# A change to a kernel

A Trainium2 kernel in raw Bass. Each change is traced through the code before it is run; then its result is given, and at the end why.

## The inputs

From the reference program:

~~~python
kernel_name = 'mk_recurrent_d1_jaxref_r4_c70a21'
~~~

The reference program's inputs, by name, type and shape:

~~~text
L0_attn_x: float32 [4, 1024, 256]
L0_attn_W_q: float32 [256, 256]
L0_attn_W_k: float32 [256, 256]
L0_attn_W_v: float32 [256, 256]
L0_attn_W_o: float32 [256, 256]
L0_ffn_wqkv: float32 [2, 256, 1536]
L0_ffn_q_scale: float32 [2, 64]
L0_ffn_k_scale: float32 [2, 64]
L0_ffn_wo: float32 [2, 512, 256]
L0_ffn_ln_g: float32 [2, 256]
L0_ffn_ln_b: float32 [2, 256]
L0_ffn_w1: float32 [2, 256, 1364]
L0_ffn_b1: float32 [2, 1364]
L0_ffn_w2: float32 [2, 682, 256]
L0_ffn_b2: float32 [2, 256]
~~~

## The kernel

This version passes the check below. Parts that the changes do not touch are left out, as marked.

~~~python
import numpy as np
import concourse.bass as bass
from concourse import mybir
from contextlib import ExitStack
F32 = mybir.dt.float32
F32R = mybir.dt.float32r
BF16 = mybir.dt.bfloat16
ALU = mybir.AluOpType
ACT = mybir.ActivationFunctionType
AX = mybir.AxisListType
P = 128
D = 256
KD = D // P
BATCH, SEQ = 4, 1024
TOK = BATCH * SEQ
TILES = TOK // P
TPB = SEQ // P
# ... lines 18 to 20 left out
CH, CD = 16, 16
GH = 4
CG = CH // GH
CS = CD ** -0.5
VW = 32
PAIRS = [(0, 0), (0, 1), (0, 2), (1, 0), (1, 1), (2, 0)]
SHIFT_ROW = len(PAIRS) * CD
SROWS = SHIFT_ROW + 2
LAYERS = 2
LH, LD = 8, 64
# ... lines 31 to 36 left out
ONE = 1
# ... lines 38 to 45 left out
def phase_project(nc, K, x, X, QKP, VA, wqk, wv):
    with ExitStack() as c:
        sb = lambda n, s, d: c.enter_context(nc.sbuf_tensor(n, s, d))
        ps = lambda n, s, d: c.enter_context(nc.psum_tensor(n, s, d))
        mine = []
        def sem(name):
            mine.append(c.enter_context(nc.semaphore(name)))
            return mine[-1]
# ... lines 54 to 70 left out
        w_loaded, w_hi, w_split = sem("p1_w_loaded"), sem("p1_w_hi"), sem("p1_w_split")
        x_loaded = [sem(f"p1_x_loaded{i}") for i in range(2)]
        stats = sem("p1_stats")
        mv_ready, ve_ready, rstd_ready = sem("p1_mv_ready"), sem("p1_ve_ready"), sem("p1_rstd_ready")
        xn_ready = sem("p1_xn_ready")
        xn_stored = [sem(f"p1_xn_stored{i}") for i in range(2)]
        t_ready, t_hi, t_lo = sem("p1_t_ready"), sem("p1_t_hi"), sem("p1_t_lo")
        q_ready, part0, rest_ready, part1, part2 = (
            sem("p1_q_ready"), sem("p1_part0"), sem("p1_rest_ready"), sem("p1_part1"), sem("p1_part2"))
        part_stored = [sem(f"p1_part_stored{i}") for i in range(2)]
        v_ready, v_copied, v_preset = sem("p1_v_ready"), sem("p1_v_copied"), sem("p1_v_preset")
        v_stored = [sem(f"p1_v_stored{i}") for i in range(2)]
# ... lines 83 to 93 left out
        def _(sp):
# ... lines 95 to 103 left out
            def rest_of(s, j, it):
# ... lines 105 to 108 left out
                sp.wait_ge(v_copied, ONE + 2 + s * 2 + 2)
                sp.dma_start(va_t[s], vaug[:, j].rearrange("p n h w -> p n (h w)")).then_inc(v_stored[j], 16)
            def step(s, j, it, final):
                store_xn(s, j, it)
                if not final and not (isinstance(s, int) and s >= SUPERS - 2):
                    sp.dma_start(xin[:, j], x_t[s + 2]).then_inc(x_loaded[j], 16)
                rest_of(s, j, it)
# ... lines 116 to 121 left out
        def _(pool):
            pool.memset(vaug[:, :, :, :, CD + 1:VW], 0.0).then_inc(v_preset, 1)
            pool.memset(vaug[:, :, :, :, CD:CD + 1], 1.0).then_inc(v_preset, 1)
            pool.sem_inc(part2, 2)
            def rstd_of(s, j):
                pool.wait_ge(mv_ready, ONE + (s + 1) * SUP)
                pool.sem_inc(K.passed, 1)
# ... lines 129 to 131 left out
            def step(s, j, it, final):
                if not final:
                    rstd_of(s + 1, 1 - j)
                for g in range(CG):
                    pool.wait_ge(part1, ONE + s * CG + g + 1)
                    pool.tensor_tensor(parts[:, g % 2, 2], rest[:, g % 2], parts[:, g % 2, 1],
                                       ALU.subtract).then_inc(part2, 1)
            steps(pool, lambda: rstd_of(0, 0), step, None)
        @block.scalar
        def _(act):
            act.wait_ge(w_loaded, ONE + 32)
            act.activation(whi[:, :, :], wst[:, :, :], ACT.Copy).then_inc(w_hi, 1)
            def hi_of(s, j):
                act.wait_ge(t_ready, ONE + s + 1)
                act.activation(thi[:, j], pT[:, :, :], ACT.Copy).then_inc(t_hi, 1)
            def step(s, j, it, final):
                if not final:
                    hi_of(s + 1, 1 - j)
                for g in range(CG):
                    u = s * CG + g
                    act.wait_ge(q_ready, ONE + u + 1)
                    act.wait_ge(part_stored[g % 2], ONE + (s * (CG // 2) + g // 2) * 16)
                    act.activation(parts[:, g % 2, 0], pQ[:, g], ACT.Copy).then_inc(part0, 1)
                    act.wait_ge(rest_ready, ONE + CG + u + 1)
                    act.activation(parts[:, g % 2, 1], rest[:, g % 2], ACT.Copy).then_inc(part1, 1)
            steps(act, lambda: hi_of(0, 0), step, None)
        @block.vector
        def _(dve):
# ... lines 160 to 163 left out
            dve.sem_inc(rest_ready, CG)
            dve.sem_inc(v_copied, 2)
            def normalise(s, j, it):
# ... lines 167 to 170 left out
                dve.sem_inc(K.passed, 1)
# ... lines 172 to 185 left out
            def step(s, j, it, final):
# ... lines 187 to 195 left out
                for v in range(2):
                    dve.wait_ge(v_ready, ONE + s * 2 + v + 1)
                    if v == 0:
                        dve.wait_ge(v_stored[j], ONE + it * 16)
                    dve.tensor_copy(vaug[:, j, 2 * v:2 * v + 2, :, 0:CD],
                                    pV[:, v].rearrange("p n (h w) -> p n h w", w=CD)).then_inc(v_copied, 1)
            steps(dve, first, step, None)
        @block.tensor
        def _(pe):
# ... lines 205 to 214 left out
            def step(s, j, it, final):
# ... lines 216 to 225 left out
                for n in range(SUP):
                    v, o = n // 2, n % 2
                    if o == 0:
                        pe.wait_ge(v_copied, ONE + s * 2 + v + 1)
                    ts = slice(n * P, (n + 1) * P)
                    terms = [(t, w, k) for k in range(KD) for t, w in ((thi, whi), (thi, wlo), (tlo, whi))]
                    for i, (t, w, k) in enumerate(terms):
                        ins = pe.matmul(pV[:, v, o], t[:, j, k, ts], w[:, k, 512:768], start=i == 0, stop=i == len(terms) - 1)
                    if o == 1:
                        ins.then_inc(v_ready, 1)
            steps(pe, first, step, None)
def phase_causal(nc, K, QKP, VA, AO):
    ITERS = BATCH * CG
# ... lines 239 to 251 stand in the diff
        return q0, (half + 1) * HALF - q0
    with ExitStack() as c:
        sb = lambda n, s, d: c.enter_context(nc.sbuf_tensor(n, s, d))
        ps = lambda n, s, d: c.enter_context(nc.psum_tensor(n, s, d))
        mine = []
# ... lines 257 to 265 stand in the diff
        nm = sb("ca_nm", [P, TPB, GH], F32)
        nms = sb("ca_nms", [P, TPB, 2, GH], BF16)
        shift = sb("ca_shift", [2 * GH, SEQ], BF16)
        pr = sb("ca_pr", [P, 2, 2, 2, 512], F32)
        ot = sb("ca_ot", [P, 2, 512], F32)
        rec = sb("ca_rec", [P, 2, SUP, GH], F32)
        att = sb("ca_att", [P, 2, SUP, GH, CD], F32)
        pS = ps("ca_pS", [P, 2, 2, 512], F32)
# ... lines 274 to 281 stand in the diff
        ot_copied, rec_done = sem("ca_ot_copied"), sem("ca_rec_done")
        att_stored = [sem(f"ca_att_stored{i}") for i in range(2)]
        va_t = VA.rearrange("(b t p) (g c) -> b g p t c", b=BATCH, p=P, g=CG)
        ao_t = AO.rearrange("(b f t p) (g c) -> b f g p t c", b=BATCH, f=2, p=P, g=CG)
        LOADS = 2 * len(PAIRS) + 1
# ... lines 287 to 297 stand in the diff
            pool.wait_ge(made, ONE + 1)
            pool.memset(mask_q[:, :], 0.0).then_inc(made, 1)
            pool.memset(mask_k[:, :], 0.0).then_inc(made, 1)
            pool.memset(mx[:, :, :, :], BIG).then_inc(made, 1)
# ... lines 302 to 307 left out
        def _(sp):
            def load(n, u):
                b, g = n // CG, n % CG
                for r, (a, k) in enumerate(PAIRS):
                    rows = slice(r * CD, (r + 1) * CD)
                    src = QKP[n].rearrange("(z h d) c s -> z c d h s", z=2, h=GH)
                    sp.dma_start(qs[rows, u], src[0, a]).then_inc(loaded[u], 16)
                    sp.dma_start(ks[rows, u], src[1, k]).then_inc(loaded[u], 16)
                sp.dma_start(va[:, u], va_t[b, g]).then_inc(loaded[u], 16)
# ... lines 317 to 344 stand in the diff
        def _(pe):
            def ring(job, n):
                pe.wait_ge(ring_free, ONE + n * RJ + job + 1)
                return pR[job % RING]
            def maxima(idx, n, u, job):
                h, i, ch = MAXJOBS[idx]
                k0 = ch * 512
                w = min((i + 1) * P - k0, 512)
                bank = ring(*job)
                diag = k0 + w == (i + 1) * P
                ins = pe.matmul(bank[:, 0:w], qs[0:SHIFT_ROW, u, h, i * P:(i + 1) * P],
                                ks[0:SHIFT_ROW, u, h, k0:k0 + w], start=True, stop=not diag)
                if diag:
                    ins = pe.matmul(bank[:, w - P:w], K.identb[:, :], mask_q[:, :], start=False, stop=True)
                ins.then_inc(ring_full, 1)
            def turn_shift(n, job):
                pe.wait_ge(split_done, ONE + n + 1)
                view = ring(*job)[0:2 * GH, :].bitcast(BF16)
                for i in range(TPB):
# ... lines 364 to 373 stand in the diff
                        diag = j * P >= half * HALF
                        ins = pe.matmul(pS[:, pair, hh, 0:w], ks[:, u, h, j * P:(j + 1) * P],
                                        qs[:, u, h, q0:q0 + w], start=True, stop=not diag)
                        if diag:
                            ins = pe.matmul(pS[:, pair, hh, 0:P], K.identb[:, :], mask_k[:, :], start=False, stop=True)
                    ins.then_inc(s_ready, 1)
            def weighted(n, u, k):
                half, j = STEPS[k]
                q0, w = span(k)
                o = q0 - half * HALF
                pe.wait_ge(p_ready, ONE + 2 + n * 2 * NSTEP + 2 * k + 2)
                if j == 0:
                    pe.wait_ge(ot_copied, ONE + n * 2 + half)
                last = j == (half + 1) * (TPB // 2) - 1
                for h in range(GH):
                    ins = pe.matmul(pO[h * VW:(h + 1) * VW, o:o + w], va[:, u, j, h * VW:(h + 1) * VW],
                                    pr[:, k % 2, h // 2, h % 2, 0:w], start=j == 0, stop=last)
                ins.then_inc(pv_done, 1)
            def turn_out(n, half, job):
                pe.wait_ge(ot_copied, ONE + n * 2 + half + 1)
                bank = ring(*job)
                for t in range(SUP):
                    ins = pe.transpose(bank[:, t * P:(t + 1) * P], ot[:, half, t * P:(t + 1) * P], K.ident[:, :])
                ins.then_inc(ring_full, 1)
            def first():
                pe.wait_ge(loaded[0], ONE + LOADS * 16)
# ... lines 400 to 433 stand in the diff
                        act.wait_ge(s_ready, ONE + n * 2 * NSTEP + 2 * k + pair + 1)
# ... lines 435 to 448 stand in the diff
            def take_max(idx, job):
                h, i, ch = MAXJOBS[idx]
                w = min((i + 1) * P - ch * 512, 512)
                jb, n = job
                dve.wait_ge(ring_full, ONE + n * RJ + jb + 1)
                dve.tensor_reduce(mx[:, i, h, ch:ch + 1], pR[jb % RING][:, 0:w], AX.X, ALU.max,
                                  negate=True).then_inc(ring_free, 1)
            def split(n, jobs_before):
                dve.wait_ge(ring_free, ONE + RING + jobs_before)
                dve.tensor_tensor(nm[:, :, :], mx[:, :, :, 0], mx[:, :, :, 1], ALU.min).then_inc(min_done, 1)
                dve.wait_ge(min_done, ONE + n + 1)
                dve.tensor_copy(nms[:, :, 0], nm[:, :, :]).then_inc(hi_done, 1)
                dve.wait_ge(hi_done, ONE + n + 1)
                dve.tensor_tensor(nms[:, :, 1], nm[:, :, :], nms[:, :, 0], ALU.subtract).then_inc(split_done, 1)
            def take_shift(job):
                jb, m = job
                dve.wait_ge(ring_full, ONE + m * RJ + jb + 1)
                dve.tensor_copy(shift[:, :], pR[jb % RING][0:2 * GH, :].bitcast(BF16)).then_inc(ring_free, 1)
            def take_out(n, half, job):
                jb, m = job
                dve.wait_ge(ring_full, ONE + m * RJ + jb + 1)
                v = pR[jb % RING][:, :].rearrange("p (t h c) -> p t h c", t=SUP, h=GH)
                dve.reciprocal(rec[:, half], v[:, :, :, CD]).then_inc(rec_done, 1)
                dve.wait_ge(rec_done, ONE + n * 2 + half + 1)
                dve.wait_ge(att_stored[half], ONE + n * 16)
                dve.tensor_tensor(att[:, half], v[:, :, :, 0:CD],
                                  rec[:, half, :, :, None].broadcast_to([P, SUP, GH, CD]),
                                  ALU.mult).then_inc(ring_free, 1)
            def first():
                for idx in range(NJ):
# ... lines 479 to 506 stand in the diff
     tc, tsn, rr, qkn, v, kt, qz, nmax, sums, rsum, pe_, pn, pt, oth, otl, x1, pX, pS) = W.tensors
    qkv_st, qkv_hi, qkv_lo = W.weights
    base, masks = K.base, K.masks
    S = W.sems
    g0 = layer * NW
    def steps(e, step):
        with e.Fori(0, NW // 4 - 1) as it:
# ... lines 514 to 521 left out
    with nc.Block() as block:
        @block.sync
        def _(sp):
            sp.dma_start(qkv_st[:, :, :], wqkv[layer].rearrange("(k p) n -> p k n", p=P)).then_inc(S["w_loaded"], 16)
            sp.dma_start(wo_st[:, :, :], wo[layer].rearrange("(k p) n -> p k n", p=P)).then_inc(S["w_loaded"], 16)
            for i, src in enumerate((q_scale, k_scale)):
                for r in range(2):
                    row = src[layer]
                    for hf in range(2):
                        o = (hf ^ r) * (LD // 2)
                        sp.dma_start(scales[:, 2 * i + r, hf * (LD // 2):(hf + 1) * (LD // 2)],
                                     row[o:o + LD // 2][None, :].broadcast_to([P, LD // 2])).then_inc(S["w_loaded"], 16)
            def load(w, j, it):
                r0 = stage_row(2 * layer, w)
                sp.dma_start(xt[:, j], X[bass.ds(r0, P), :]).then_inc(S["x_loaded"][j], 16)
                sp.dma_start(hs[:, j], X[bass.ds(r0 - 1, P), P:D]).then_inc(S["x_loaded"][j], 16)
            for w in range(4):
                load(w, w, 0)
            def step(w, j, it):
                sp.wait_ge(S["x1_ready"], ONE + 2 + g0 + w + 1)
                sp.dma_start(X[bass.ds(stage_row(2 * layer + 1, w), P), :], x1[:, j % 2])\
                  .then_inc(S["x1_stored"][j % 2], 16)
                nxt = ahead(w, j, it, 4)
                if nxt:
                    load(*nxt)
# ... lines 547 to 549 left out
            sp.sem_inc(K.passed, 1)
        @block.gpsimd
        def _(pool):
            def squares(w, j, it):
                pool.wait_ge(S["k_copied"], ONE + g0 + w + 1)
                pool.wait_ge(S["ss_ready"], ONE + g0 + w)
                pool.tensor_tensor(sq[:, :], qk[:, j % 2], qk[:, j % 2], ALU.mult).then_inc(S["sq_ready"], 1)
            def rotated(w, j, it):
                pool.wait_ge(S["added"], ONE + g0 + w)
                t = w % TPB
                for z in range(2):
                    src = qk[:, j % 2, z * INNER:(z + 1) * INNER].rearrange("p (h f d) -> p h f d", f=2, d=LD // 2)
                    dst = tsn[:, z * INNER:(z + 1) * INNER].rearrange("p (h f d) -> p h f d", f=2, d=LD // 2)
                    s = tab[:, t, 2 * z + 1].rearrange("p (f d) -> p f d", f=2)[:, None].broadcast_to([P, LH, 2, LD // 2])
                    pool.tensor_tensor(dst, src[:, :, ::-1, :], s, ALU.mult).then_inc(S["ts_ready"], 1)
                pool.wait_ge(S["ss_ready"], ONE + g0 + w + 1)
                pool.sem_inc(K.passed, 1)
# ... lines 567 to 579 stand in the diff
                    rotated(*nxt)
            pool.memset(qz[:, :, :], 0.0).then_inc(S["cleared"], 1)
            pool.memset(kt[:, :, 1], 0.0).then_inc(S["cleared"], 1)
            pool.memset(v[:, 3], 0.0).then_inc(S["cleared"], 1)
            pool.wait_ge(S["tab_ready"], ONE + layer + 1)
# ... lines 585 to 591 stand in the diff
        def _(act):
            act.wait_ge(S["w_loaded"], ONE + (layer + 1) * 10 * 16)
            act.activation(qkv_hi[:, :, :], qkv_st[:, :, :], ACT.Copy).then_inc(S["w_hi"], 1)
            act.activation(wo_hi[:, :, :], wo_st[:, :, :], ACT.Copy).then_inc(S["w_hi"], 1)
            def turned(w, j, it):
                act.wait_ge(S["t_ready"], ONE + g0 + w + 1)
                act.activation(thi[:, j % 2], pX[:, 0, 0:D].rearrange("p (k t) -> p k t", k=KD), ACT.Copy)\
                   .then_inc(S["t_hi"], 1)
            def copy_q(w, j, it):
                act.wait_ge(S["q_ready"], ONE + g0 + w + 1)
                act.activation(qk[:, j % 2, 0:INNER], pX[:, 1], ACT.Copy).then_inc(S["q_copied"], 1)
            def copy_k(w, j, it):
                act.wait_ge(S["k_ready"], ONE + g0 + w + 1)
                act.activation(qk[:, j % 2, INNER:2 * INNER], pX[:, 2], ACT.Copy).then_inc(S["k_copied"], 1)
            def exps(w, j, it, hf):
                act.wait_ge(S["max_ready"], ONE + 2 * (g0 + w) + hf + 1)
                for h in range(4 * hf, 4 * hf + 4):
                    ins = act.activation(pe_[:, h], pS[:, h // 2, h % 2], ACT.Exp, bias=nmax[:, h:h + 1],
                                         accum_out=sums[:, h:h + 1])
                ins.then_inc(S["exp_done"], 1)
            def copy_p(w, j, it, ch):
                act.wait_ge(S["pt_ready"], ONE + 4 * (g0 + w) + ch + 1)
                act.activation(pt[:, ch], pX[:, (0, 1, 3, 0)[ch]], ACT.Copy).then_inc(S["pt_even"], 1)
            def copy_kt(w, j, it):
# ... lines 616 to 626 stand in the diff
                a1 = ahead(w, j, it, 1)
                a3 = ahead(w, j, it, 3)
                exps(w, j, it, 0)
                if a2:
                    copy_q(*a2)
# ... lines 632 to 643 stand in the diff
        @block.vector
        def _(dve):
            dve.wait_ge(S["w_hi"], ONE + 2 * layer + 2)
            dve.tensor_tensor(qkv_lo[:, :, :], qkv_st[:, :, :], qkv_hi[:, :, :].bitcast(F32), ALU.subtract)\
               .then_inc(S["w_split"], 1)
            dve.tensor_tensor(wo_lo[:, :, :], wo_st[:, :, :], wo_hi[:, :, :].bitcast(F32), ALU.subtract)\
               .then_inc(S["w_split"], 1)
            dve.tensor_tensor(tab[:, :, :, :].rearrange("p t f d -> p t (f d)"),
                              base[:, :, :, :].rearrange("p t f d -> p t (f d)"),
                              scales[:, :, :].rearrange("p f d -> p (f d)")[:, None, :].broadcast_to([P, TPB, 4 * LD]),
                              ALU.mult).then_inc(S["tab_ready"], 1)
            def lo_of(w, j, it):
# ... lines 656 to 664 stand in the diff
                t = w % TPB
                c = tab[:, t].rearrange("p (z f) d -> p z f d", z=2)[:, :, 0][:, :, None, :].broadcast_to([P, 2, LH, LD])
                dve.tensor_tensor(tc[:, :].rearrange("p (z h d) -> p z h d", z=2, h=LH),
                                  qk[:, j % 2].rearrange("p (z h d) -> p z h d", z=2, h=LH), c, ALU.mult)\
                   .then_inc(S["tc_ready"], 1)
            def sum_squares(w, j, it):
                dve.wait_ge(S["sq_ready"], ONE + g0 + w + 1)
                dve.wait_ge(S["ssc_ready"], ONE + g0 + w)
                dve.tensor_reduce(ss[:, j % 2], sq[:, :].rearrange("p (h d) -> p h d", d=LD), AX.X, ALU.add)\
# ... lines 674 to 679 left out
            def unit(w, j, it):
                dve.wait_ge(S["added"], ONE + g0 + w + 1)
                dve.wait_ge(S["rs_ready"], ONE + g0 + w + 1)
                dve.tensor_tensor(qkn[:, :].rearrange("p (h d) -> p h d", d=LD),
# ... lines 684 to 703 stand in the diff
            def lo_out(w, j, it):
                dve.wait_ge(S["ot_hi"], ONE + g0 + w + 1)
                dve.tensor_tensor(otl[:, :], pX[:, 2], oth[:, :].bitcast(F32), ALU.subtract).then_inc(S["ot_lo"], 1)
            def residual(w, j, it):
                dve.wait_ge(S["wo_ready"], ONE + g0 + w + 1)
                dve.wait_ge(S["x1_stored"][j % 2], ONE + (layer * (NW // 2) + (w // 2)) * 16)
                dve.tensor_tensor(x1[:, j % 2], pX[:, 0, 0:D], xt[:, j], ALU.add).then_inc(S["x1_ready"], 1)
# ... lines 711 to 741 stand in the diff
                    add(*a2)
                if a1:
                    maxima(*a1, 0)
                if a3:
                    lo_of(*a3)
                if a1:
                    maxima(*a1, 1)
            steps(dve, step)
        @block.tensor
        def _(pe):
            def turn_h(w, j, it):
# ... lines 753 to 756 left out
                pe.transpose(pX[:, 0, P:D], hs[:, j], K.ident[:, :]).then_inc(S["t_ready"], 1)
            def project(w, j, it):
                pe.wait_ge(S["t_lo"], ONE + g0 + w + 1)
                for z in range(3):
# ... lines 761 to 766 left out
                    else:
                        pe.wait_ge(S["qt_copied"], ONE + g0 + w)
                        pe.wait_ge(S["v_copied"], ONE + g0 + w)
# ... lines 770 to 774 left out
                    ins.then_inc((S["q_ready"], S["k_ready"], S["v_ready"])[z], 1)
            def turn_p(w, j, it, ch, bank):
                pe.wait_ge(S["pn_ready"], ONE + 2 * (g0 + w) + ch // 2 + 1)
# ... lines 778 to 782 left out
            def values(w, j, it, ch):
# ... lines 784 to 795 left out
            def attend(w, j, it):
# ... lines 797 to 805 left out
                pe.wait_ge(S["v_copied"], ONE + g0 + last)
                pe.wait_ge(S["qt_copied"], ONE + 1 + g0 + w + 1)
# ... lines 808 to 812 left out
            def turn_qk(w, j, it):
# ... lines 814 to 820 left out
                pe.wait_ge(S["v_copied"], ONE + g0 + last)
                for ch in range(4):
                    ins = pe.transpose(pX[:, 3, ch * P:(ch + 1) * P], qkn[:, ch * P:(ch + 1) * P], K.ident[:, :])
                ins.then_inc(S["qt_ready"], 1)
# ... lines 825 to 831 left out
            def score(w, j, it, hf):
                if hf == 0:
                    pe.wait_ge(S["kt_copied"], ONE + 1 + g0 + w + 1)
                    pe.wait_ge(S["qt_copied"], ONE + 1 + g0 + w + 1)
                pe.wait_ge(S["exp_done"], ONE + 2 * (g0 + w) + hf + 1)
                kind = it % 2 if j == 0 else (2 if j % 2 else 1)
# ... lines 838 to 845 left out
            pe.wait_ge(S["cleared"], ONE + 3 * layer + 3)
# ... lines 847 to 853 left out
            def step(w, j, it):
                a1, a2, a3 = (ahead(w, j, it, n) for n in (1, 2, 3))
# ... lines 856 to 868 left out
def phase_feed(nc, K, W, F, layer, X, ln_g, ln_b, w1, b1, w2, b2):
# ... lines 870 to 876 left out
    S = F.sems
    g0 = layer * NS
# ... lines 879 to 888 left out
    with nc.Block() as block:
        @block.sync
        def _(sp):
            def load(dst, src, columns=False):
                sp.dma_start(dst, src, allow_slow_non_contiguous=columns).then_inc(S["w_loaded"], 16)
# ... lines 894 to 899 left out
            sp.wait_ge(S["cleared"], ONE + 3 * layer + 3)
# ... lines 901 to 915 left out
            def store(s, j):
                sp.wait_ge(S["x2_ready"], ONE + 2 + SUP * (g0 + s + 1))
                sp.dma_start(X[bass.ds(row(2 * layer + 2, s), N), :].rearrange("(n p) d -> p n d", p=P), x2[:, j])\
                  .then_inc(S["x2_stored"][j], 16)
# ... lines 920 to 925 left out
            def step(s, j, it):
                if within(s, 2) is not None:
                    sp.wait_ge(S["hn_ready"], ONE + g0 + s + 1)
                    load_h(s + 2, j)
                store(s - 1, 1 - j)
                if within(s, 1) is not None:
                    sp.wait_ge(S["xb_ready"], ONE + g0 + s)
                    load_x(s + 1, 1 - j)
# ... lines 934 to 936 left out
            sp.sem_inc(K.passed, 1)
        @block.gpsimd
        def _(pool):
            pool.memset(w1_st[:, :, HA + HID:2 * HA], 0.0).then_inc(S["cleared"], 1)
            pool.memset(w2_st[:, HC - 1], 0.0).then_inc(S["cleared"], 1)
            pool.memset(b1g[:, :], 0.0).then_inc(S["cleared"], 1)
            def rstd_of(s, j):
                pool.wait_ge(S["mv_ready"], ONE + (g0 + s + 1) * SUP)
                pool.sem_inc(K.passed, 1)
# ... lines 946 to 953 left out
            def split(s, j, ch):
                u = (g0 + s) * HC + ch
                pool.wait_ge(S["act_ready"], ONE + 2 + u + 1)
                pool.sem_inc(K.passed, 1)
                pool.tensor_scalar(ahi[:, j, ch], af[:, ch % 2], 1.0, None, ALU.mult).then_inc(S["a_hi"], 1)
                pool.wait_ge(S["a_hi"], ONE + u + 1)
                pool.tensor_tensor(alo[:, j, ch], af[:, ch % 2], ahi[:, j, ch].bitcast(F32), ALU.subtract)\
                    .then_inc(S["a_lo"], 1)
# ... lines 962 to 970 left out
            def step(s, j, it):
                if within(s, 0) is not None:
                    body(s, j, it)
# ... lines 974 to 978 left out
        def _(act):
            act.wait_ge(S["w_loaded"], ONE + (layer + 1) * 10 * 16)
            act.wait_ge(S["cleared"], ONE + 3 * layer + 3)
            act.activation(w1_hi[:, :, :], w1_st[:, :, :], ACT.Copy).then_inc(S["w_hi"], 1)
            act.activation(w2_hi[:, :, :], w2_st[:, :, :], ACT.Copy).then_inc(S["w_hi"], 1)
            def turned(s, j):
# ... lines 985 to 990 left out
                act.activation(thi[:, j], hf[:, :, :], ACT.Copy).then_inc(S["t_hi"], 1)
# ... lines 992 to 1001 left out
            def step(s, j, it):
                if within(s, 1) is not None:
                    turned(s + 1, 1 - j)
                if within(s, 0) is not None:
                    gelus(s, j)
            steps(act, step)
        @block.vector
        def _(dve):
# ... lines 1010 to 1014 left out
            def normalise(s, j, it):
# ... lines 1016 to 1019 left out
                dve.sem_inc(K.passed, 1)
# ... lines 1021 to 1027 left out
            def lo_of(s, j):
                dve.wait_ge(S["t_hi"], ONE + g0 + s + 1)
                dve.tensor_tensor(tlo[:, j], hf[:, :, :], thi[:, j].bitcast(F32), ALU.subtract).then_inc(S["t_lo"], 1)
            def gated(s, j, ch):
# ... lines 1032 to 1034 left out
                dve.scalar_tensor_tensor(af[:, ch % 2], pH[:, ch % 2, 0], b1a[:, ch:ch + 1], gl[:, ch % 2],
                                         ALU.add, ALU.mult).then_inc(S["act_ready"], 1)
# ... lines 1037 to 1052 left out
            def step(s, j, it):
                if within(s, 1) is not None:
                    lo_of(s + 1, 1 - j)
                if within(s, 0) is not None:
                    body(s, j, it)
                residual(s - 1, 1 - j, it - 1 + j)
            steps(dve, step)
        @block.tensor
        def _(pe):
# ... lines 1062 to 1094 left out
            def step(s, j, it):
                if within(s, 1) is not None:
                    turn(s + 1, 1 - j)
                if within(s, 0) is not None:
                    up(s, j)
                down(s - 1, 1 - j)
            steps(pe, step)
def phase_output(nc, K, AO, X, x, wo, out):
    with ExitStack() as c:
        sb = lambda n, s, d: c.enter_context(nc.sbuf_tensor(n, s, d))
        ps = lambda n, s, d: c.enter_context(nc.psum_tensor(n, s, d))
        mine = []
        def sem(name):
            mine.append(c.enter_context(nc.semaphore(name)))
            return mine[-1]
# ... lines 1110 to 1122 left out
        w_loaded, w_hi, w_split = sem("p3_w_loaded"), sem("p3_w_hi"), sem("p3_w_split")
        a_loaded = [sem(f"p3_a_loaded{i}") for i in range(2)]
        f_loaded = [sem(f"p3_f_loaded{i}") for i in range(2)]
        stored = [sem(f"p3_stored{i}") for i in range(2)]
        t_ready, t_hi, t_lo = sem("p3_t_ready"), sem("p3_t_hi"), sem("p3_t_lo")
        o_ready, prod_ready, gate_ready, res_ready = (
            sem("p3_o_ready"), sem("p3_prod_ready"), sem("p3_gate_ready"), sem("p3_res_ready"))
# ... lines 1130 to 1138 left out
        def _(sp):
            sp.dma_start(wst[:, :, :], wo.rearrange("(k p) n -> p k n", p=P)).then_inc(w_loaded, 16)
            def load(s, j):
                sp.dma_start(a[:, j], tiles(AO)[s]).then_inc(a_loaded[j], 16)
                r0 = 2 * LAYERS * ST_ROWS + s * SUP * P + s // 2 + 1
                sp.dma_start(f[:, j], X[bass.ds(r0, SUP * P), :].rearrange("(n p) d -> p n d", p=P))\
                  .then_inc(f_loaded[j], 16)
                sp.dma_start(xi[:, j], tiles(x)[s]).then_inc(f_loaded[j], 16)
            load(0, 0)
            load(1, 1)
            def step(s, j, it, more):
                sp.wait_ge(res_ready, ONE + s + 1)
                sp.dma_start(tiles(out)[s], res[:, j]).then_inc(stored[j], 16)
                if not (isinstance(s, int) and s + 2 >= SUPERS):
                    load(s + 2, j)
# ... lines 1154 to 1157 left out
        def _(act):
            act.wait_ge(w_loaded, ONE + 16)
            act.activation(whi[:, :, :], wst[:, :, :], ACT.Copy).then_inc(w_hi, 1)
            def hi_of(s, j):
                act.wait_ge(t_ready, ONE + s + 1)
                act.activation(thi[:, j], pT[:, :, :], ACT.Copy).then_inc(t_hi, 1)
            hi_of(0, 0)
            def step(s, j, it, more):
                if more:
                    hi_of(s + 1, 1 - j)
                act.wait_ge(f_loaded[j], ONE + (it + 1) * 32)
                act.activation(gate[:, j], f[:, j], ACT.Silu).then_inc(gate_ready, 1)
            steps(act, step)
        @block.vector
        def _(dve):
# ... lines 1173 to 1179 left out
            dve.sem_inc(prod_ready, 2)
            def step(s, j, it, more):
                if more:
                    lo_of(s + 1, 1 - j)
                dve.wait_ge(gate_ready, ONE + s + 1)
                for v in range(2):
                    dve.wait_ge(o_ready, ONE + 2 * s + v + 1)
                    dve.tensor_tensor(prod[:, j, 2 * v:2 * v + 2], pO[:, v], gate[:, j, 2 * v:2 * v + 2],
                                      ALU.mult).then_inc(prod_ready, 1)
                dve.wait_ge(prod_ready, ONE + 2 + 2 * s + 2)
                dve.wait_ge(stored[j], ONE + it * 16)
                dve.tensor_tensor(res[:, j], prod[:, j], xi[:, j], ALU.add).then_inc(res_ready, 1)
            steps(dve, step)
        @block.tensor
        def _(pe):
# ... lines 1195 to 1222 left out
def start_at_one(e, sems):
    for s in sems:
        for x in (s if isinstance(s, list) else [s]):
            e.sem_inc(x, ONE)
# ... lines 1227 to 1229 left out
    sb = lambda n, s, d: c.enter_context(nc.sbuf_tensor("w_" + n, s, d))
# ... lines 1231 to 1244 left out
        ps("pX", [P, 4, 512], F32), ps("pS", [P, 4, 2, 2 * P], F32))
def feed_tensors(nc, c, F):
    sb = lambda n, s, d: c.enter_context(nc.sbuf_tensor("f_" + n, s, d))
# ... lines 1248 to 1259 left out
def program(nc, x, wqk, wv, woc, wqkv, wo, q_scale, k_scale, ln_g, ln_b, w1, b1, w2, b2, tables, out):
    with ExitStack() as c:
        sb = lambda n, s, d: c.enter_context(nc.sbuf_tensor(n, s, d))
# ... lines 1263 to 1266 left out
        K = Named()
        K.passed = c.enter_context(nc.semaphore("passed"))
        K.ident = sb("ident", [P, P], F32)
        K.identb = sb("identb", [P, P], BF16)
        K.mhalf = sb("mhalf", [P, 2 * LH], F32)
        K.zeros = sb("zeros", [(2 * LAYERS + 1) * BATCH, D], F32)
        K.masks = sb("masks", [P, 3, 4 * P], BF16)
        K.base = sb("base", [P, TPB, 4, LD], F32)
# ... lines 1275 to 1286 left out
        with nc.Block() as block:
            @block.gpsimd
            def _(pool):
# ... lines 1290 to 1311 left out
            def _(dve):
# ... lines 1313 to 1318 left out
            def _(sp):
# ... lines 1320 to 1339 left out
def rotary_tables():
    f = np.float32
    half = np.arange(0, LD, 2, dtype=f)
# ... lines 1343 to 1346 left out
    scale = base[None, :] ** ((t - SEQ // 2) / f(P // 2))[:, None]
# ... lines 1348 to 1372 left out
~~~

## The check

Each version is built for the chip and then run in the instruction-level simulator with its race detector on. The run must end, and the outputs must be finite and agree with the reference within bounds. A version can fail by a data race, a semaphore race, a deadlock, NaN or inf, wrong values, a read of memory that it has not written, or a refusal by the build. The simulator fills memory that was never written with NaN and refuses most reads of bytes that still belong to an earlier tile.

## Change 1, to the kernel above

~~~diff
--- before.py
+++ after.py
@@ -239,13 +239,34 @@
     RING = 3
     MAXJOBS = [(h, i, ch) for i in range(TPB) for h in range(GH) for ch in range(1 + i // 4)]
     NJ = len(MAXJOBS)
-    PER = 5
+    FIRST = 3
+    PER = [2, 4, 5, 5, 5, 6, 6, 6, 6, 0, 0, 0]
     STEPS = [(0, j) for j in range(TPB // 2)] + [(1, j) for j in range(TPB)]
     NSTEP = len(STEPS)
-    SHIFT_STEP = 10
+    SHIFT_STEP = 9
+    LATE_STEP = 1
     OUT_STEP = 5
     RJ = NJ + 3
     HALF = SEQ // 2
+    SLOTS = 3
+    LOOPS = (ITERS - 2) // SLOTS
+    def plan(started, more):
+        at, chunk, index = {}, 0, NJ if started else NJ + 1
+        for k in range(-1, NSTEP):
+            todo = []
+            if more:
+                for _ in range(FIRST if k < 0 else PER[k]):
+                    todo.append(("max", chunk))
+                    chunk += 1
+                if k == SHIFT_STEP:
+                    todo.append(("shift", 0))
+            if k == LATE_STEP and started:
+                todo.append(("out", 1))
+            if k == OUT_STEP:
+                todo.append(("out", 0))
+            at[k] = [(index + i, *t) for i, t in enumerate(todo)]
+            index += len(todo)
+        return at, index
     def span(k):
         half, j = STEPS[k]
         q0 = max(half * HALF, j * P)
@@ -257,9 +278,9 @@
         def sem(name):
             mine.append(c.enter_context(nc.semaphore(name)))
             return mine[-1]
-        qs = sb("ca_qs", [SROWS, 2, GH, SEQ], BF16)
-        ks = sb("ca_ks", [SROWS, 2, GH, SEQ], BF16)
-        va = sb("ca_va", [P, 2, TPB, GH * VW], F32)
+        qs = sb("ca_qs", [SROWS, SLOTS, GH, SEQ], BF16)
+        ks = sb("ca_ks", [SROWS, SLOTS, GH, SEQ], BF16)
+        va = sb("ca_va", [P, SLOTS, TPB, GH * VW], F32)
         mask_q = sb("ca_mask_q", [P, P], BF16)
         mask_k = sb("ca_mask_k", [P, P], BF16)
         mx = sb("ca_mx", [P, TPB, GH, 2], F32)
@@ -274,8 +295,8 @@
         pR = [ps(f"ca_pR{i}", [P, 512], F32) for i in range(RING)]
         pO = ps("ca_pO", [P, 512], F32)
         made = sem("ca_made")
-        loaded = [sem(f"ca_loaded{i}") for i in range(2)]
-        shifted = [sem(f"ca_shifted{i}") for i in range(2)]
+        loaded = [sem(f"ca_loaded{i}") for i in range(SLOTS)]
+        shifted = [sem(f"ca_shifted{i}") for i in range(SLOTS)]
         ring_full, ring_free = sem("ca_ring_full"), sem("ca_ring_free")
         min_done, hi_done, split_done = sem("ca_min_done"), sem("ca_hi_done"), sem("ca_split_done")
         s_ready, p_ready, pv_done = sem("ca_s_ready"), sem("ca_p_ready"), sem("ca_pv_done")
@@ -287,11 +308,12 @@
         block = c.enter_context(nc.Block())
         def run(e, first, step):
             first()
-            with e.Fori(0, ITERS // 2 - 1) as it:
-                for u in range(2):
-                    step(it * 2 + u, u, it, True)
-            step(ITERS - 2, 0, ITERS // 2 - 1, True)
-            step(ITERS - 1, 1, ITERS // 2 - 1, False)
+            step(0, 0, 0, False, True)
+            with e.Fori(0, LOOPS) as it:
+                for u in range(1, SLOTS + 1):
+                    step(it * SLOTS + u, u % SLOTS, it + u // SLOTS, True, True)
+            for n in range(LOOPS * SLOTS + 1, ITERS):
+                step(n, n % SLOTS, n // SLOTS, True, n < ITERS - 1)
         @block.gpsimd
         def _(pool):
             pool.memset(ks[SHIFT_ROW:SROWS, :, :, :], 1.0).then_inc(made, 1)
@@ -317,28 +339,28 @@
             def place_shift(u, jobs):
                 sp.wait_ge(ring_free, ONE + RING + jobs)
                 for part in range(2):
-                    for h in range(GH):
-                        sp.dma_start(qs[SHIFT_ROW + part:SHIFT_ROW + part + 1, u, h, :],
-                                     shift[part * GH + h:part * GH + h + 1, :]).then_inc(shifted[u], 16)
+                    sp.dma_start(qs[SHIFT_ROW + part, u, :, :],
+                                 shift[part * GH:(part + 1) * GH, :]).then_inc(shifted[u], 16)
             def store(n, half, jobs):
                 sp.wait_ge(ring_free, ONE + RING + jobs)
                 sp.dma_start(ao_t[n // CG, half, n % CG], att[:, half].rearrange("p t h d -> p t (h d)"))\
                   .then_inc(att_stored[half], 16)
             def first():
                 sp.wait_ge(made, ONE + 6)
-                load(0, 0)
-                load(1, 1)
+                for n in range(SLOTS):
+                    load(n, n)
                 place_shift(0, NJ + 1)
-            def step(n, u, it, more):
-                start = n * RJ + NJ + 1
-                store(n, 0, start + (OUT_STEP * PER if more else 0) + 1)
-                if more:
-                    place_shift(1 - u, start + 1 + NJ + 1)
-                store(n, 1, start + (RJ if more else 2))
-                if not (isinstance(n, int) and n + 2 >= ITERS):
-                    sp.wait_ge(pv_done, ONE + (n + 1) * NSTEP)
-                    load(n + 2, u)
+            def step(n, u, it, started, more):
+                at, _ = plan(started, more)
+                for job, kind, half in sum(at.values(), []):
+                    if kind == "out":
+                        store(n - half, half, n * RJ + job + 1)
+                    elif kind == "shift":
+                        place_shift((u + 1) % SLOTS, n * RJ + job + 1)
+                    if kind == "out" and half == 1 and not (isinstance(n, int) and n - 1 + SLOTS >= ITERS):
+                        load(n - 1 + SLOTS, (u - 1) % SLOTS)
             run(sp, first, step)
+            store(ITERS - 1, 1, (ITERS - 1) * RJ + NJ + 3)
             for half in range(2):
                 sp.wait_ge(att_stored[half], ONE + ITERS * 16)
         @block.tensor
@@ -364,10 +386,10 @@
                     ins = pe.transpose(view[:, i * P:(i + 1) * P], nms[:, i].rearrange("p a h -> p (a h)"),
                                        K.identb[:, :])
                 ins.then_inc(ring_full, 1)
-            def scores(n, u, k):
+            def scores(n, u, k, pairs=range(2)):
                 half, j = STEPS[k]
                 q0, w = span(k)
-                for pair in range(2):
+                for pair in pairs:
                     pe.wait_ge(p_ready, ONE + n * 2 * NSTEP + 2 * k + pair + 1)
                     for hh in range(2):
                         h = pair * 2 + hh
@@ -400,34 +422,37 @@
                 for idx in range(NJ):
                     maxima(idx, 0, 0, (idx, 0))
                 turn_shift(0, (NJ, 0))
-            def step(n, u, it, more):
-                job = [NJ + 1]
-                def take():
-                    job[0] += 1
-                    return job[0] - 1, n
+            def step(n, u, it, started, more):
+                at, _ = plan(started, more)
+                def do(jobs):
+                    for job, kind, which in jobs:
+                        if kind == "max":
+                            maxima(which, n + 1, (u + 1) % SLOTS, (job, n))
+                        elif kind == "shift":
+                            turn_shift(n + 1, (job, n))
+                        else:
+                            turn_out(n - which, which, (job, n))
                 if more:
-                    pe.wait_ge(loaded[1 - u], ONE + (it + 1 + u) * LOADS * 16)
-                pe.wait_ge(shifted[u], ONE + (it + 1) * 2 * GH * 16)
-                idx = 0
+                    pe.wait_ge(loaded[(u + 1) % SLOTS], ONE + (it + 1 + (u + 1) // SLOTS) * LOADS * 16)
+                do(at[-1])
+                pe.wait_ge(shifted[u], ONE + (it + 1) * 2 * 16)
                 for k in range(NSTEP):
-                    scores(n, u, k)
+                    scores(n, u, k, [0])
+                    do(at[k][:2])
+                    scores(n, u, k, [1])
+                    do(at[k][2:4])
                     if k:
                         weighted(n, u, k - 1)
-                    if k == OUT_STEP:
-                        turn_out(n, 0, take())
-                    if more:
-                        for _ in range(min(PER, NJ - idx)):
-                            maxima(idx, n + 1, 1 - u, take())
-                            idx += 1
-                        if k == SHIFT_STEP:
-                            turn_shift(n + 1, take())
-                weighted(n, u, NSTEP - 1)
-                turn_out(n, 1, take())
+                    elif started:
+                        weighted(n - 1, (u - 1) % SLOTS, NSTEP - 1)
+                    do(at[k][4:])
             pe.wait_ge(made, ONE + 6)
             run(pe, first, step)
+            weighted(ITERS - 1, (ITERS - 1) % SLOTS, NSTEP - 1)
+            turn_out(ITERS - 1, 1, (NJ + 2, ITERS - 1))
         @block.scalar
         def _(act):
-            def step(n, u, it, more):
+            def step(n, u, it, started, more):
                 for k in range(NSTEP):
                     q0, w = span(k)
                     for pair in range(2):
@@ -435,14 +460,16 @@
                         act.wait_ge(pv_done, ONE + n * NSTEP + max(k - 1, 0))
                         act.activation(pr[:, k % 2, pair, :, 0:w], pS[:, pair, :, 0:w], ACT.Exp,
                                        scale=CS).then_inc(p_ready, 1)
+                    if k == 0 and started:
+                        copy_out(n - 1, 1)
                     if k == TPB // 2:
                         copy_out(n, 0)
-                copy_out(n, 1)
             def copy_out(n, half):
                 act.wait_ge(pv_done, ONE + n * NSTEP + (TPB // 2, NSTEP)[half])
                 act.activation(ot[:, half], pO[:, :], ACT.Copy).then_inc(ot_copied, 1)
             act.sem_inc(p_ready, 2)
             run(act, lambda: None, step)
+            copy_out(ITERS - 1, 1)
         @block.vector
         def _(dve):
             start_at_one(dve, mine)
@@ -479,28 +506,22 @@
                     take_max(idx, (idx, 0))
                 split(0, NJ)
                 take_shift((NJ, 0))
-            def step(n, u, it, more):
-                job = [NJ + 1]
-                def take():
-                    job[0] += 1
-                    return job[0] - 1, n
-                idx = 0
-                for k in range(NSTEP):
-                    if k == OUT_STEP:
-                        take_out(n, 0, take())
-                    if more:
-                        for _ in range(min(PER, NJ - idx)):
-                            take_max(idx, take())
-                            idx += 1
-                            if idx == NJ:
-                                split(n + 1, n * RJ + job[0])
-                        if k == SHIFT_STEP:
-                            dve.wait_ge(shifted[u], ONE + (it + 1) * 2 * GH * 16)
-                            take_shift(take())
-                take_out(n, 1, take())
+            def step(n, u, it, started, more):
+                at, _ = plan(started, more)
+                for job, kind, which in sum(at.values(), []):
+                    if kind == "max":
+                        take_max(which, (job, n))
+                        if which == NJ - 1:
+                            split(n + 1, n * RJ + job + 1)
+                    elif kind == "shift":
+                        dve.wait_ge(shifted[u], ONE + (it + 1) * 2 * 16)
+                        take_shift((job, n))
+                    else:
+                        take_out(n - which, which, (job, n))
             dve.wait_ge(made, ONE + 6)
             dve.sem_inc(ring_free, RING)
             run(dve, first, step)
+            take_out(ITERS - 1, 1, (NJ + 2, ITERS - 1))
 def phase_window(nc, K, W, layer, X, wqkv, wo, q_scale, k_scale):
     NW = TILES
     (wo_st, wo_hi, wo_lo, scales, tab, xt, hs, thi, tlo, qk, sq, ss, ssc, rs,
@@ -567,13 +588,6 @@
                 pool.tensor_scalar(ssc[:, :], ss[:, j % 2], 1e-24, None, ALU.max).then_inc(S["ssc_ready"], 1)
                 pool.wait_ge(S["ssc_ready"], ONE + g0 + w + 1)
                 pool.tensor_tensor(rs[:, j % 2], ssc[:, :], K.mhalf[:, :], ALU.pow).then_inc(S["rs_ready"], 1)
-            def scale(w, j, it):
-                for hf in range(2):
-                    pool.wait_ge(S["rsum_ready"], ONE + 2 * (g0 + w) + hf + 1)
-                    pool.sem_inc(K.passed, 1)
-                    for h in range(4 * hf, 4 * hf + 4):
-                        ins = pool.tensor_scalar(pn[:, h], pe_[:, h], rsum[:, h:h + 1], None, ALU.mult)
-                    ins.then_inc(S["pn_ready"], 1)
             def rope(nxt):
                 if nxt:
                     squares(*nxt)
@@ -585,7 +599,6 @@
             rope((0, 0, 0))
             rope((1, 1, 0))
             def step(w, j, it):
-                scale(w, j, it)
                 rope(ahead(w, j, it, 2))
             steps(pool, step)
         @block.scalar
@@ -616,11 +629,23 @@
                 act.wait_ge(S["kt_ready"], ONE + g0 + w + 1)
                 act.activation(kt[:, :, j % 2], pX[:, 1].rearrange("p (c t) -> p c t", c=4), ACT.Copy)\
                    .then_inc(S["kt_copied"], 1)
+            def copy_v(w, j, it):
+                act.wait_ge(S["v_ready"], ONE + g0 + w + 1)
+                act.activation(v[:, j], pX[:, 3], ACT.Copy).then_inc(S["v_copied"], 1)
+            def copy_qz(w, j, it):
+                act.wait_ge(S["qt_ready"], ONE + g0 + w + 1)
+                for r in range(2):
+                    rows = slice(r * LD, (r + 1) * LD)
+                    ins = act.activation(qz[rows, r:LH:2, :], pX[rows, 3].rearrange("p (c t) -> p c t", c=4), ACT.Copy)
+                ins.then_inc(S["qt_copied"], 1)
+            act.wait_ge(S["cleared"], ONE + 3 * layer + 3)
             for w in range(2):
                 turned(w, w, 0)
                 copy_q(w, w, 0)
                 copy_k(w, w, 0)
+                copy_v(w, w, 0)
             copy_kt(0, 0, 0)
+            copy_qz(0, 0, 0)
             turned(2, 2, 0)
             def step(w, j, it):
                 a2 = ahead(w, j, it, 2)
@@ -632,12 +657,14 @@
                 exps(w, j, it, 1)
                 if a2:
                     copy_k(*a2)
+                    copy_v(*a2)
                 copy_p(w, j, it, 0)
                 copy_p(w, j, it, 2)
                 act.wait_ge(S["ot_ready"], ONE + g0 + w + 1)
                 act.activation(oth[:, :], pX[:, 2], ACT.Copy).then_inc(S["ot_hi"], 1)
                 if a1:
                     copy_kt(*a1)
+                    copy_qz(*a1)
                 if a3:
                     turned(*a3)
             steps(act, step)
@@ -656,9 +683,6 @@
                 dve.wait_ge(S["t_hi"], ONE + g0 + w + 1)
                 dve.tensor_tensor(tlo[:, j % 2], pX[:, 0, 0:D].rearrange("p (k t) -> p k t", k=KD),
                                   thi[:, j % 2].bitcast(F32), ALU.subtract).then_inc(S["t_lo"], 1)
-            def copy_v(w, j, it):
-                dve.wait_ge(S["v_ready"], ONE + g0 + w + 1)
-                dve.tensor_copy(v[:, j], pX[:, 3]).then_inc(S["v_copied"], 1)
             def cosines(w, j, it):
                 dve.wait_ge(S["k_copied"], ONE + g0 + w + 1)
                 dve.wait_ge(S["added"], ONE + g0 + w)
@@ -684,20 +708,18 @@
                                   rr[:, :].rearrange("p (h d) -> p h d", d=LD),
                                   rs[:, j % 2][:, :, None].broadcast_to([P, 2 * LH, LD]), ALU.mult)\
                    .then_inc(S["qkn_ready"], 1)
-            def copy_qz(w, j, it):
-                dve.wait_ge(S["qt_ready"], ONE + g0 + w + 1)
-                for r in range(2):
-                    rows = slice(r * LD, (r + 1) * LD)
-                    ins = dve.tensor_copy(qz[rows, r:LH:2, :], pX[rows, 3].rearrange("p (c t) -> p c t", c=4))
-                ins.then_inc(S["qt_copied"], 1)
             def maxima(w, j, it, hf):
                 dve.wait_ge(S["s_ready"], ONE + 2 * (g0 + w) + hf + 1)
                 dve.tensor_reduce(nmax[:, 4 * hf:4 * hf + 4],
                                   pS[:, 2 * hf:2 * hf + 2].rearrange("p b h k -> p (b h) k"), AX.X, ALU.max,
                                   negate=True).then_inc(S["max_ready"], 1)
-            def inverse(w, j, it, hf):
+            def normalise(w, j, it, hf):
                 dve.wait_ge(S["exp_done"], ONE + 2 + 2 * (g0 + w) + hf + 1)
                 dve.reciprocal(rsum[:, 4 * hf:4 * hf + 4], sums[:, 4 * hf:4 * hf + 4]).then_inc(S["rsum_ready"], 1)
+                dve.wait_ge(S["rsum_ready"], ONE + 2 * (g0 + w) + hf + 1)
+                for h in range(4 * hf, 4 * hf + 4):
+                    ins = dve.tensor_scalar(pn[:, h], pe_[:, h], rsum[:, h:h + 1], None, ALU.mult)
+                ins.then_inc(S["pn_ready"], 1)
             def copy_p(w, j, it, ch):
                 dve.wait_ge(S["pt_ready"], ONE + 4 * (g0 + w) + ch + 1)
                 dve.tensor_copy(pt[:, ch], pX[:, (0, 1, 3, 0)[ch]]).then_inc(S["pt_odd"], 1)
@@ -711,31 +733,25 @@
             dve.wait_ge(S["cleared"], ONE + 3 * layer + 3)
             for w in range(2):
                 lo_of(w, w, 0)
-                copy_v(w, w, 0)
                 cosines(w, w, 0)
                 sum_squares(w, w, 0)
                 add(w, w, 0)
                 if w == 0:
                     unit(0, 0, 0)
-            copy_qz(0, 0, 0)
             maxima(0, 0, 0, 0)
             lo_of(2, 2, 0)
             maxima(0, 0, 0, 1)
             def step(w, j, it):
                 a1, a2, a3 = (ahead(w, j, it, n) for n in (1, 2, 3))
-                inverse(w, j, it, 0)
-                inverse(w, j, it, 1)
                 if a1:
                     unit(*a1)
-                if a2:
-                    copy_v(*a2)
+                normalise(w, j, it, 0)
+                normalise(w, j, it, 1)
                 copy_p(w, j, it, 1)
                 copy_p(w, j, it, 3)
                 lo_out(w, j, it)
                 if a2:
                     cosines(*a2)
-                if a1:
-                    copy_qz(*a1)
                 residual(w, j, it)
                 if a2:
                     sum_squares(*a2)
~~~

### Trace

1. Hunks in order.
- Causal constants: `PER` becomes a list, and `plan`, `SLOTS`, `LOOPS` and `LATE_STEP` appear.
- `qs`, `ks`, `va`, `loaded` and `shifted` go from 2 to 3 slots.
- `run`: one peeled step, a loop of three, then three explicit steps.
- sync: `place_shift` becomes two DMAs, and `step` is driven by `plan`.
- tensor: scores are split by pair, and the last `weighted` and second `turn_out` move into the next step.
- scalar: `copy_out(n, 1)` moves likewise.
- vector: jobs come from `plan`.
- Window: `scale` leaves gpsimd for vector `normalise`; `copy_v` and `copy_qz` leave vector for scalar; `unit` comes earlier.

2. Trip counts. ITERS = 16 and LOOPS = 14 // 3 = 4. The peeled step is n=0. The loop gives n = 3it+u = 1..12, with slot u % 3 = n % 3 and trip it + u // 3 = n // 3 (n=3: slot 0, trip 1; n=12: slot 0, trip 4). Then come n = 13, 14, 15, with `more` False only at 15. Every n runs once.

3. Job numbers. NJ = 16 + 32 = 48, RJ = 51. FIRST + PER = 3 + 2+4+5+5+5+6+6+6+6 = 48, so every maximum is taken. `first` uses jobs 0..48. Step 0 starts at 49 and has 48+1+1 = 50 jobs, ending before 99. Step 1 starts at 51+48 = 99 and has 51 jobs, up to 149; step 2 starts at 102+48 = 150. Step 15 has jobs 48 and 49, and the tail uses NJ+2 = 50. 51 is divisible by RING, so `job % RING` equals the global index modulo 3. The final store waits for 15*51+51 jobs, which is the total.

4. Do tensor and vector agree on job order? Tensor takes `at[k][:2]`, `[2:4]`, `[4:]`, and vector takes the flat list. At k=5 there are six maxima and then the output, in both. At k=9 only the shift exists, and it runs between the score pairs. Its `split_done` comes from vector after job `which == NJ - 1` at k=8, and vector waits on nothing later there. The orders match.

5. Is the deferred `weighted` a cycle? Step n, k=0: pair 0 needs p_ready ONE+24n+1, that is 24n-1 exps. Pair 1 needs 24n exps. `weighted(n-1, .., 11)` needs ONE+2+24(n-1)+24, again 24n exps, all from the previous step. Scalar's first exp of step n waits for pv_done ONE+12n, which that `weighted` supplies without needing the new exp. Scalar then runs `copy_out(n-1, 1)`, and `weighted(n, 0)` at k=1 waits for ot_copied ONE+2n, which this copy supplies. Step 15 places output 1 between the pairs of k=1; it needs only the k=0 exps and that copy. Output 0 at k=5 needs the copy after k=4, which needs `weighted` 3. No cycle.

6. Overwrites in the causal phase. `weighted(n-1, 11)` reads `pr[:, 1]`; exp k=1 writes it after pv_done 12n. `ot[:, 1]` is rewritten only after a `weighted` that follows the previous `turn_out` on tensor, where the Trainium skill's TensorE page says matmuls complete in program order. `pO` is restarted behind ot_copied. `pS` (4 banks), `pR` (3) and `pO` (1) fill 8 banks, as before.

7. Slot reuse. Sync in step n stores output (n-1, 1), then loads n+2 into slot (u-1) % 3, which n-1 used. The store waited for ring_free of the `turn_out` that follows `weighted(n-1, 11)`, so the old readers are done. Step 1 loads 3, step 13 loads 15, step 14 skips. `loaded` is awaited at ((n+1) // 3 + 1)*208. `shifted` rises 32 per use, and both tensor and vector wait for (it+1)*32. `store` numbers per half run 0..15, matching `att_stored` ONE+n*16.

8. Is the new DMA operand legal? `qs[SHIFT_ROW + part, u, :, :]` is one partition, four rows of 1024; the source is four partitions of 1024, so both count 4096 elements in the order h, s. `u` and `h` are adjacent in the row, so the run stays inside partition 96 or 97. The Trainium skill's DMA page says the partition comes from dim 0 only. Whether an integer index keeps a one-row partition dim is the builder's affair and does not show in the printed lines. This stays a residual risk.

9. Space: qs and ks grow 8 KiB each and va 4 KiB. The causal tensors come to about 87 KiB; the rest cannot be formed, as the allocation nesting is left out.

10. Window, `normalise`. `rsum_ready` is awaited before `rsum` is used as a pointer scalar, which the VectorE page's warning on same-engine reads requires. Before `pn` is overwritten, vector's own `copy_p(w-1, 3)` has waited for all four `pt_ready` of w-1. `pe_` and `sums` of w are rewritten by `exps(w+1)` only after max_ready(w+1), which vector gives after `normalise(w)`. One difference stands out: printed `tensor_scalar` sites elsewhere put `sem_inc(K.passed, 1)` between wait and operation (old `scale`, `split`), and here it is gone. The wait still precedes the operation on the same queue; the Trainium skill does not say that such an increment is needed. The data order holds, and only an unseen builder rule could object.

11. `unit(w+1)` now runs before exp_done(w) is awaited. Is `qkn` still being read? Vector's `maxima(w, .., 1)` waited for s_ready of w, which tensor raises after the transposes of `turn_qk(w)`. For w=0 the prologue's `maxima(0, 0, 0, 1)` does it. Closed.

12. gpsimd without `scale`. `rope(w+2)` rewrites `rs[:, j % 2]`, which `unit(w)` reads. `squares` waits k_copied(w+2); scalar gives that after `exps(w, 1)`, after max_ready(w), after `unit(w)`. `tsn` is held by `added` and `sq` by `ss_ready`.

13. Copies on scalar. `act.wait_ge(S["cleared"], ONE + 3 * layer + 3)` orders the `qz` and `v[:, 3]` memsets first; those memsets wait on nothing printed. `v` slot (w+2) % 4 was last read by `values(w-1)`, earlier on tensor than project(w+2). Bank 3 order on scalar is v(w+2), p2(w), qz(w+1); tensor guards v and q with explicit v_copied and qt_copied waits in `project`, `attend` and `turn_qk`. Vector no longer reads bank 3, so no new pair of readers meets there. `turned(w+3)` follows `copy_qz(w+1)`, and `lo_of(w+3)` on vector follows `maxima(w+1, 0)`, which needs kt and qt copied and `exp_done` of `exps(w, 0)`, among others. In the prologue scalar copies v(1) before kt(0) and qz(0), the order that was split over two engines before. Lines 778 to 831 are partly left out.

14. Weighing. Counts, slots and waits all close. The riskiest new access is the deferred read of `pr` and `va` by `weighted(n-1, ..)`, closed by scalar's pv_done wait at ONE + n*NSTEP and by sync's ring_free wait before the load. What remains is build acceptance: the integer partition index, and `tensor_scalar` straight after a wait. The forecast is a pass, with a build refusal as the chief alternative.

Verdict before the run: it passes the check (chance of passing: 62 in 100).

### Result

The version was refused by the build.

~~~text
ValueError: I-1267: neuron-cc cannot compile the DMA traced at kernel.py:342. Its destination access pattern on ca_qs is [[1024, 4], [1, 1024]] ([step, count] in elements, after Bass reshaped it to match the other side), starting at element 1179648. Dim 0 has a step of 1024, but dim 0 on SB visits partitions, which are 12288 elements apart in this tensor. To stay inside one partition, make that partition dim 0 with a count of 1 and put the steps in later dims, for example tile[p : p + 1, :].rearrange("o (a b) -> o a b", b=...). To visit several partitions, step a multiple of 12288 elements, or issue one DMA for each step of dim 0.
  line 1387, in kernel: r = run_bass_kernel_spmd(nc, [arrays], core_ids=[0])
~~~

## Trying a fix

The message refuses the destination in `place_shift`. Its start, 1179648 = 96 * 12288, is row `SHIFT_ROW`, slot 0, `part` 0. `qs[SHIFT_ROW + part, u, :, :]` leaves [[1024, 4], [1, 1024]]: dim 0 is the four heads, 1024 elements apart, where partitions are 12288 apart. Step 8 left the integer index open; the change's merged DMA set it off. A repair must put one partition of `qs` in dim 0. The source's four heads lie in four partitions, so its dim 0 is the head; a destination [1, 4, 1024] would not share its shape. One DMA per head, which the message offers, gives both sides [1, 1024]. Each use then adds 2 * GH * 16 to `shifted[u]`, so both waits must count that. No other printed DMA has this slip.

~~~diff
--- before.py
+++ after.py
@@ -340,6 +340,7 @@
                 sp.wait_ge(ring_free, ONE + RING + jobs)
                 for part in range(2):
-                    sp.dma_start(qs[SHIFT_ROW + part, u, :, :],
-                                 shift[part * GH:(part + 1) * GH, :]).then_inc(shifted[u], 16)
+                    for h in range(GH):
+                        sp.dma_start(qs[SHIFT_ROW + part:SHIFT_ROW + part + 1, u, h, :],
+                                     shift[part * GH + h:part * GH + h + 1, :]).then_inc(shifted[u], 16)
             def store(n, half, jobs):
                 sp.wait_ge(ring_free, ONE + RING + jobs)
@@ -436,5 +437,5 @@
                     pe.wait_ge(loaded[(u + 1) % SLOTS], ONE + (it + 1 + (u + 1) // SLOTS) * LOADS * 16)
                 do(at[-1])
-                pe.wait_ge(shifted[u], ONE + (it + 1) * 2 * 16)
+                pe.wait_ge(shifted[u], ONE + (it + 1) * 2 * GH * 16)
                 for k in range(NSTEP):
                     scores(n, u, k, [0])
@@ -515,5 +516,5 @@
                             split(n + 1, n * RJ + job + 1)
                     elif kind == "shift":
-                        dve.wait_ge(shifted[u], ONE + (it + 1) * 2 * 16)
+                        dve.wait_ge(shifted[u], ONE + (it + 1) * 2 * GH * 16)
                         take_shift((job, n))
                     else:
~~~

Each destination is now one row with a one-partition dim 0, the form the version before the change used. Eight DMAs raise `shifted[u]` by 128 per use, and tensor and vector both wait for (it + 1) * 128, so neither proceeds early nor hangs. No space is added. The build stopped early, so the new schedule and window moves are still untested; a hidden fault there is the main risk. A pass is more likely than not. Chance of passing: 77 in 100.

The patched version passed the check.

The run confirms that eight one-row DMAs per use, with both waits raised to match, build and run in the simulator; the patched version was not run on a chip. The patch cures the refused pattern and gives up the merge into two DMAs. "would not share its shape" is true, but alone it does not show that such a pair is refused.

## Why change 1 failed

The deciding rule comes from the message: dim 0 of an access pattern on SB visits partitions, so its step must be a whole number of them. The Trainium skill's page "DMA: Bandwidth & Descriptors" also says that the DGE takes the partition from dim 0 only. Before the change, the one-row slice `SHIFT_ROW + part:SHIFT_ROW + part + 1` kept the partition as dim 0.

On a chip. The build refuses this version, so no program exists and nothing reaches a chip.

The trace in hindsight. Step 8 stood at the faulty place and left it open. It quoted `qs[SHIFT_ROW + part, u, :, :]`, claimed that the run "stays inside partition 96 or 97", then cited the dim-0 rule and handed the leading dim to the builder. That claim needs a one-partition dim 0, which the refused pattern lacks. The removed lines, which sliced one row where the new line has an integer, were the hint. Writing out the [step, count] list without a one-row dim puts the heads first, and the step's own cited rule then decides the case. Matching 4096 elements on both sides settled only the count. Step 14 named the index as a residual risk but still forecast a pass. It also put `tensor_scalar` straight after a wait beside it; the patched version keeps that form and passes, so the check has no objection to it. Step 9's total of about 87 KiB is slightly high: taking SUP as 4, the printed causal shapes sum to about 85 KiB.

To carry over. When a change rewrites the SBUF side of a DMA, as in merging per-row DMAs into one, write out the [step, count] list of the SBUF side and check that dim 0 still steps whole partitions; an integer index on the partition axis removes that dim, while a one-row slice keeps it.
